# A change to a kernel

A Trainium2 kernel in raw Bass. Each change is traced through the code before it is run; then its result is given, and at the end why.

## The inputs

The reference program's inputs, by name, type and shape:

~~~text
x: float32 [12500, 64]
src: int32 [212500]
dst: int32 [212500]
edge_attr_16: float32 [212500, 16]
L0_gnn_enc_W: float32 [64, 64]
L0_gnn_enc_b: float32 [64]
L0_gnn_msg_W1: float32 [3, 144, 64]
L0_gnn_msg_b1: float32 [3, 64]
L0_gnn_msg_W2: float32 [3, 64, 64]
L0_gnn_msg_b2: float32 [3, 64]
L0_gnn_gru_Wih: float32 [3, 64, 192]
L0_gnn_gru_Whh: float32 [3, 64, 192]
L0_gnn_gru_bih: float32 [3, 192]
L0_gnn_gru_bhh: float32 [3, 192]
L0_gnn_ro_W1: float32 [64, 64]
L0_gnn_ro_b1: float32 [64]
L0_gnn_ro_W2: float32 [64, 64]
L0_gnn_ro_b2: float32 [64]
~~~

## The kernel

This version passes the check below. Parts that the changes do not touch are left out, as marked.

~~~python
import concourse.bass as bass
from concourse import mybir
from contextlib import ExitStack
F32 = mybir.dt.float32
BF16 = mybir.dt.bfloat16
I32 = mybir.dt.int32
U32 = mybir.dt.uint32
ALU = mybir.AluOpType
ACT = mybir.ActivationFunctionType
AX = mybir.AxisListType
LAYERS = 3
HID = 64
EDGE_DIM = 16
NODES = 12500
EDGES = 212500
EDGE_TILES = 8
STEP = EDGE_TILES * 128
STEPS = -(-EDGES // STEP)
WINDOW = 96
FEATS = WINDOW + EDGE_DIM
KEDGE = FEATS + 1
LOOP_STEPS = 8
LOOPS = STEPS // LOOP_STEPS
CHUNK = 468
CPART = CHUNK // 4
CHUNKS = -(-NODES // CHUNK)
LOOPED = CHUNKS - 1
HALF = LOOP_STEPS // 2
NPAD = CHUNKS * CHUNK
NWIN = NPAD + WINDOW
MAX_PASSES = NODES // WINDOW + 1
LAST_NODES = NODES - (CHUNKS - 1) * CHUNK
LAST_PARTS = -(-LAST_NODES // 8) * 2
NLAST = (CHUNKS - 1) * CHUNK + LAST_PARTS * 4
GATHER_SLOTS = LOOP_STEPS
LAST_EDGES = EDGES - (STEPS - 1) * STEP
LAST_TILES = -(-LAST_EDGES // 128)
LAST_ROWS = LAST_EDGES - (LAST_TILES - 1) * 128
SHORT = 16 * (EDGE_TILES - LAST_TILES)
CREDIT = GATHER_SLOTS
PAIRS = CHUNKS // 2
X_PIECES = [(0, 2), (2, 8), (8, 14), (14, 20), (20, CHUNKS)]
ENC_STORES = PAIRS + 1
RANGES_AFTER = 8
WEIGHTS = 15
ONES = 5
assert CHUNKS == 2 * PAIRS + 1 and LOOPED == LOOPS
GRU_OPS = 6
NORM_OPS = 9
EPS = 1e-5
def build(nc, io):
    with ExitStack() as ctx:
        def sb(name, shape, dt=F32):
            return ctx.enter_context(nc.sbuf_tensor(name, shape, dt))
        def sem(name):
            return ctx.enter_context(nc.semaphore(name))
        p_tab = [nc.dram_tensor(f"p_tab{l}", [NPAD, HID], F32).ap() for l in range(LAYERS)]
        q_tab = [nc.dram_tensor(f"q_tab{l}", [NWIN, HID], F32).ap() for l in range(LAYERS)]
# ... lines 59 to 61 left out
        stair_i = sb("stair_i", [1, STEPS], I32)
        stair = sb("stair", [1, STEPS])
        rungs_i = sb("rungs_i", [1, MAX_PASSES], I32)
        rungs = sb("rungs", [1, MAX_PASSES])
        enc_w = sb("enc_w", [128, HID])
        enc_b = sb("enc_b", [128, 1])
        enc_wt_b = sb("enc_wt_b", [128, HID + 1])
        enc_w1 = sb("enc_w1", [HID + 1, 2 * HID])
        w1_nodes = sb("w1_nodes", [128, LAYERS, 2 * HID])
        w2t_b2 = sb("w2t_b2", [HID, LAYERS, HID + 1])
        wih = sb("wih", [HID, LAYERS, 3 * HID])
        gate_w = sb("gate_w", [128, LAYERS, 4 * HID])
        sum_w = sb("sum_w", [HID + 1, LAYERS, 4 * HID])
        bias_zr = sb("bias_zr", [128, LAYERS])
# ... lines 76 to 83 left out
        units = sb("units", [STEPS // 2, 128])
        dst_i = sb("dst_i", [128, STEPS, EDGE_TILES], I32)
# ... lines 86 to 94 left out
        passes_f = sb("passes_f", [1, 1])
        late_n = sb("late_n", [1, 1])
        slow_f = sb("slow_f", [1, 1])
        flags = sb("flags", [1, 2], I32)
        state = sb("state", [128, NWIN])
        sums = sb("sums", [128, NWIN])
        idx = [sb(f"idx{h}", [128, HALF, EDGE_TILES], U32) for h in range(2)]
        p_src_all = sb("p_src", [128, GATHER_SLOTS, EDGE_TILES, HID])
        p_src = [p_src_all[:, s] for s in range(GATHER_SLOTS)]
        dst_steps = p_src_all[0:STEPS // 2, 0:4].rearrange("p s g f -> p (s g f)").bitcast(I32).rearrange("p (j e) -> p j e", j=2)
        hot_t = [sb(f"hot_t{s}", [128, EDGE_TILES, WINDOW], BF16) for s in range(2)]
        hot = [sb(f"hot{s}", [128, EDGE_TILES, WINDOW]) for s in range(2)]
        pick = [sb(f"pick{s}", [128, STEP]) for s in range(2)]
        source = sb("source", [128, LAYERS, 2, HID])
# ... lines 109 to 111 left out
        chunk_sum = sb("chunk_sum", [HID + 1, CHUNK])
        zr = sb("zr", [128, CHUNK])
        n_hi = sb("n_hi", [128, CHUNK])
        zdiff = sb("zdiff", [128, CHUNK])
        h_next = sb("h_next", [128, CHUNK])
        rn, npre, diff = n_hi[0:HID, :], zdiff[0:HID, :], h_next[0:HID, :]
        stage = [sb(f"stage{s}", [CPART, 2, 4, HID]) for s in range(2)]
        hid = sb("hid", [HID + 1, CHUNK])
        x_rows = sb("x_rows", [CPART, 4, HID])
        y = sb("y", [CPART, 4, HID])
        yc = sb("yc", [CPART, 4, HID])
        ysq = sb("ysq", [CPART, 4, HID])
        ysum = sb("ysum", [CPART, 4])
# ... lines 125 to 130 left out
        bank = [ctx.enter_context(nc.psum_tensor(f"bank{i}", [128, 512], F32)) for i in range(5)]
        iota_ps = bank[0][:, 0:WINDOW]
        sum_ps = bank[1]
        zr_ps, n_ps, pq_ps = bank[2], bank[3], bank[4]
        hott_ps = ctx.enter_context(nc.psum_tensor("hott_ps", [128, STEP], BF16))
        pre_ps = [ctx.enter_context(nc.psum_tensor(f"pre_ps{s}", [128, EDGE_TILES, HID], F32)) for s in range(2)]
        low_ps, high_ps = (pre_ps[s].rearrange("p g f -> p (g f)")[:, 0:STEPS] for s in range(2))
        consts = sem("consts")
        dst_in = sem("dst_in")
        steps_in = sem("steps_in")
        weights_in = sem("weights_in")
# ... lines 142 to 145 left out
        vw_ps = sem("vw_ps")
        vw_sb = sem("vw_sb")
        zero_rows = sem("zero_rows")
        zeroed = sem("zeroed")
        cleared = sem("cleared")
        sums_clear = sem("sums_clear")
        state_in = sem("state_in")
        bias_ready = sem("bias_ready")
        enc_in = sem("enc_in")
        ones_in = sem("ones_in")
        x_in = [sem(f"x_in{q}") for q in range(len(X_PIECES))]
        w1_ps = sem("w1_ps")
        w1_sb = sem("w1_sb")
        enc_projected = sem("enc_projected")
        enc_staged = sem("enc_staged")
        stored = [sem(f"stored{s}") for s in range(2)]
# ... lines 162 to 187 left out
        staged = sem("staged")
# ... lines 189 to 195 left out
        def done(k):
            return k + (CREDIT + 1)
        def slot_free(k, slots=2):
            return k + (CREDIT + 1 - slots)
        def single_free(k):
            return k + CREDIT
        def arrivals(k, s, each, slots=2):
            return (k - s) * (each // slots) + each
        def cols(c):
            return bass.ds(c * CHUNK, CHUNK)
        def before(l, c):
            return c + l * CHUNKS
        def stored_before(l, c):
            return 32 * (c + CHUNKS * l) + 16 * ENC_STORES
        def p_stored(eng, l):
            eng.wait_ge(stored[0], 16 * (ENC_STORES // 2) if l == 0 else 32 * CHUNKS * l + 16 * ENC_STORES)
            if l == 0:
                eng.wait_ge(stored[1], 16 * (ENC_STORES // 2))
        def q_stored(eng, l):
            eng.wait_ge(stored[0], 32 * CHUNKS * l + 16 * ENC_STORES)
            if l == 0:
                eng.wait_ge(stored[1], 16 * ENC_STORES)
        def enc_pair(i):
            return range(2 * i, min(2 * i + 2, CHUNKS))
        def enc_rows(table, i):
            rows = table.rearrange("(c p j) f -> p c (j f)", p=CPART, j=4)
            return rows[:, 2 * i:2 * i + len(enc_pair(i))]
        def settle(eng):
            eng.sem_inc(pace, 1)
        def load_flags(eng):
            eng.wait_ge(windows, 1)
            return (eng.value_load(flags[0:1, 0:1], min_val=1, max_val=MAX_PASSES),
                    eng.value_load(flags[0:1, 1:2], min_val=0, max_val=STEPS + MAX_PASSES))
        def run_layer(eng, l, passes, slow, lead=None, front=None, back=None, trail=None, chunk_begin=None,
                      chunk_stage=None, end_pass=None, end_passes=None):
            k0 = 0 if l == 0 else passes * (l * STEPS)
            last = k0 + passes * STEPS - 1
            def part(what, i, k, g, j):
                if what:
                    n = i * LOOP_STEPS + j
                    what(l, n, k + n, (g[0] + n, g[1]), j % GATHER_SLOTS)
            def round_of_steps(i, k, g, with_chunks, first=False, final=False):
                for j in range(LOOP_STEPS):
                    if j + 2 < LOOP_STEPS or not final:
                        part(lead, i, k, g, j + 2)
                    if j + 1 < LOOP_STEPS or not final:
                        part(front, i, k, g, j + 1)
                    if j or not first:
                        part(trail, i, k, g, j - 1)
                    if with_chunks and chunk_stage and final and j == LOOP_STEPS - 1:
                        chunk_begin(l, LOOPED)
                    part(back, i, k, g, j)
                    if with_chunks and chunk_stage:
                        if not final:
                            if j == 0:
                                chunk_begin(l, i - 1)
                            chunk_stage(l, j, i - 1, k + i * LOOP_STEPS - 1)
                        else:
                            half = j // HALF
                            if j % HALF == 0:
                                chunk_begin(l, i - 1 + half)
                            for stage_n in range(2 * (j % HALF), 2 * (j % HALF) + 2):
                                chunk_stage(l, stage_n, i - 1 + half, k + i * LOOP_STEPS + half * HALF - 1)
            def one_pass(k, g, with_chunks):
                part(lead, 0, k, g, 0)
                part(lead, 0, k, g, 1)
                part(front, 0, k, g, 0)
                round_of_steps(0, k, g, False, first=True)
                with eng.Fori(1, LOOPS - 1) as i:
                    round_of_steps(i, k, g, with_chunks)
                round_of_steps(LOOPS - 1, k, g, with_chunks, final=True)
                part(trail, LOOPS - 1, k, g, LOOP_STEPS - 1)
            with eng.If(slow == 0):
                one_pass(k0, (l * STEPS, l), True)
            with eng.Else():
                with eng.Fori(0, passes) as w:
                    one_pass(k0 + w * STEPS, (0, 0), False)
                    if end_pass:
                        end_pass(l, w, k0 + w * STEPS + (STEPS - 1))
                if end_passes:
                    end_passes(l)
                if chunk_stage:
                    with eng.Fori(0, LOOPED) as c:
                        chunk_begin(l, c)
                        for j in range(LOOP_STEPS):
                            chunk_stage(l, j, c, last)
                    chunk_begin(l, LOOPED)
            if chunk_stage:
                for j in range(LOOP_STEPS):
                    chunk_stage(l, j, LOOPED, last)
        def parts(c):
            return LAST_PARTS if isinstance(c, int) and c == CHUNKS - 1 else CPART
        def chunk_rows(table, c, n=CPART):
            rows = table.rearrange("(c p j) f -> c p j f", p=CPART, j=4)
            return rows[bass.ds(c, 1), 0:n].rearrange("o p j f -> (o p) j f")
        enc_ps_of = [pq_ps, sum_ps]
        def pq_view(ps, n=CPART):
            return ps[0:n, :].rearrange("p (j t f) -> p j t f", j=4, t=2)
        block = ctx.enter_context(nc.Block())
        @block.sync
        def _(sp):
            sp.dma_start(enc_wt_b[HID:128, :], io["enc_wt_b"]).then_inc(enc_in, 16)
            sp.dma_start(w1_nodes[HID:128], io["w1_nodes"]).then_inc(enc_in, 16)
            for q, (first, end) in enumerate(X_PIECES[:3]):
                piece = slice(first * CHUNK, end * CHUNK)
                sp.dma_start(sums[0:HID, piece], io["x_t"][:, piece]).then_inc(x_in[q], 16)
            def enc_store(table, n):
                sp.wait_ge(enc_staged, n + 1)
                settle(sp)
                width = len(enc_pair(n % ENC_STORES))
                sp.dma_start(enc_rows(table, n % ENC_STORES),
                             stage[n % 2][:, 0:width].rearrange("p c j f -> p c (j f)")).then_inc(stored[n % 2], 16)
            for n in range(ENC_STORES):
                enc_store(p_tab[0], n)
            sp.wait_ge(zeroed, 1)
            sp.dma_start(q_tab[0][NPAD:NWIN, :], zeros[0:WINDOW, 0:HID]).then_inc(zero_rows, 16)
            for n in range(ENC_STORES, 2 * ENC_STORES):
                enc_store(q_tab[0][0:NPAD, :], n)
            for l in range(1, LAYERS):
                sp.dma_start(q_tab[l][NLAST:NWIN, :].rearrange("(p j) f -> p j f", j=2),
                             zeros[0:(NWIN - NLAST) // 2, 0:2 * HID].rearrange("p (j f) -> p j f", j=2)).then_inc(zero_rows, 16)
            passes, slow = load_flags(sp)
            def lead(l, m, k, g, s):
                if s % HALF == 0:
                    h = s // HALF
                    sp.wait_ge(added, done(k) - (HALF + 1))
                    settle(sp)
                    sp.dma_start(idx[h][:], io["src"][:, bass.ds(m, HALF), :]).then_inc(idx_in[h], 16)
            def front(l, m, k, g, s):
                s = s % 2
                if isinstance(m, int) and m == 0:
                    q_stored(sp, l)
                sp.wait_ge(combined, slot_free(k))
                settle(sp)
                sp.dma_start(pick[s][WINDOW:FEATS, :], io["edge_t"][bass.ds(m, 1)].rearrange("o d e -> (o d) e")).then_inc(edge_in[s], 16)
                base = sp.value_load(base_i[0:1, bass.ds(m, 1)], min_val=0, max_val=NODES)
                sp.dma_start(source[0:WINDOW, l, s, :], q_tab[l][bass.ds(base, WINDOW), :]).then_inc(edge_in[s], 16)
            def end_pass(l, w, k):
                sp.sem_inc(pass_read, 1)
                sp.wait_ge(windows, (passes + 1) * l + w + 2)
                settle(sp)
            def end_passes(l):
                sp.wait_ge(windows, (passes + 1) * (l + 1) + 1)
                settle(sp)
            def chunk_begin(l, c):
                pass
            def chunk_stage(l, j, c, last):
                if l == LAYERS - 1 and j == 2:
                    sp.wait_ge(norm, c * NORM_OPS + 1)
                    settle(sp)
                    sp.dma_start(x_rows[0:parts(c)], chunk_rows(io["x_pad"], c, parts(c))).then_inc(xr_in, 16)
            sp.wait_ge(cleared, ONES)
            sp.wait_ge(zero_rows, 16 * LAYERS)
            for l in range(LAYERS):
                run_layer(sp, l, passes, slow, lead, front, None, None, chunk_begin, chunk_stage, end_pass, end_passes)
        @block.gpsimd
        def _(pool):
            nc.gpsimd.memset(ident[:], 1.0).then_inc(consts, 1)
            nc.gpsimd.iota(iota_i[:], pattern=[[1, WINDOW]], base=0, channel_multiplier=0)
            final = (LOOPS - 1) * LOOP_STEPS
            nc.gpsimd.iota(stair_i[:, 0:final], pattern=[[CHUNK, LOOPS - 1], [0, LOOP_STEPS]], base=0, channel_multiplier=0)
            nc.gpsimd.iota(stair_i[:, final:STEPS], pattern=[[CHUNK, 2], [0, HALF]], base=(LOOPS - 1) * CHUNK,
                           channel_multiplier=0)
            nc.gpsimd.iota(rungs_i[:], pattern=[[WINDOW, MAX_PASSES]], base=0, channel_multiplier=0)
            pool.wait_ge(consts, 1)
            nc.gpsimd.affine_select(out=ident[:], in_=ident[:], compare_op=ALU.is_equal, fill=0.0, base=0,
                                    pattern=[[-1, 128]], channel_multiplier=1).then_inc(consts, 1)
            pool.dma_start(enc_w[HID:128, :], io["enc_W"]).then_inc(weights_in, 16)
            pool.dma_start(enc_b[HID:128, :], io["enc_b"]).then_inc(weights_in, 16)
            pool.dma_start(w2t_b2[:], io["w2t_b2"]).then_inc(weights_in, 16)
            pool.dma_start(wih[:], io["wih"]).then_inc(weights_in, 16)
            pool.dma_start(bias_zr[:], io["bih"][0:128, :]).then_inc(weights_in, 16)
            pool.dma_start(bias_hzr[:], io["bhh"][0:128, :]).then_inc(weights_in, 16)
            pool.dma_start(bias_in[:], io["bih"][128:192, :]).then_inc(weights_in, 16)
            pool.dma_start(bias_hn[HID:128, :], io["bhh"][128:192, :]).then_inc(weights_in, 16)
            pool.dma_start(ro_w1[HID:128, :], io["ro_W1"]).then_inc(weights_in, 16)
            pool.dma_start(ro_b1[:], io["ro_b1"]).then_inc(weights_in, 16)
            pool.dma_start(ro_w2b[:], io["ro_w2b"]).then_inc(weights_in, 16)
            for s in range(2):
                pool.dma_start(source[WINDOW:KEDGE, :, s, :], io["w1_edge"]).then_inc(weights_in, 16)
            pool.wait_ge(setup, 1)
            pool.dma_start(gate_w[HID:128, :, 0:2 * HID], io["whh"][:, :, 0:2 * HID]).then_inc(weights_in, 16)
            pool.dma_start(gate_w[HID:128, :, 3 * HID:4 * HID], io["whh"][:, :, 2 * HID:3 * HID]).then_inc(weights_in, 16)
            pool.wait_ge(consts, 2)
            ones = (pick[0][WINDOW:128, :], msg[0][:], pick[1][WINDOW:128, :], msg[1][:], hid[HID:HID + 1, :])
            for n, rows in enumerate(ones):
                if n:
                    pool.wait_ge(cleared, n)
                nc.gpsimd.memset(rows, 1.0).then_inc(cleared, 1)
            passes, slow = load_flags(pool)
            def lead(l, m, k, g, s):
                h = s // HALF
                if s % HALF == 0:
                    pool.wait_ge(idx_in[h], arrivals(k, s, 16, LOOP_STEPS))
                pool.wait_ge(added, slot_free(k, GATHER_SLOTS))
                settle(pool)
                short = isinstance(m, int) and m == STEPS - 1
                for t in range(LAST_TILES if short else EDGE_TILES):
                    rows = LAST_ROWS if short and t == LAST_TILES - 1 else 128
                    pool.indirect_dma_start(
                        out=p_src[s][0:rows, t, :], out_offset=None, in_=p_tab[l][0:NODES, :],
                        in_offset=bass.IndirectOffsetOnAxis(ap=idx[h][0:rows, s % HALF, t:t + 1], axis=0)).then_inc(gathered[s], 16)
            def end_pass(l, w, k):
                pool.wait_ge(added, done(k))
                settle(pool)
                each = 16 * EDGE_TILES * STEPS // GATHER_SLOTS
                pool.inc_swdge_sem(gathered, [each] * (GATHER_SLOTS - 1) + [each - SHORT], mode="sub")
                pool.sem_inc(pass_read, 1)
            for l in range(LAYERS):
                p_stored(pool, l)
                run_layer(pool, l, passes, slow, lead, end_pass=end_pass)
        @block.tensor
        def _(pe):
            pe.sem_inc(flipped, CREDIT)
            pe.sem_inc(combined, CREDIT)
            pe.sem_inc(scattered, CREDIT)
            pe.sem_inc(projected, 1)
            pe.sem_inc(hid_ps, 1)
            pe.wait_ge(enc_in, 32)
            nc.tensor.matmul(zr_ps[0:HID + 1, 0:2 * HID], enc_wt_b[HID:128, :], w1_nodes[HID:128, 0, :],
                             start=True, stop=True).then_inc(w1_ps, 1)
            pe.wait_ge(w1_sb, 1)
            def enc_project(n):
                i, half = n % ENC_STORES, n // ENC_STORES
                if n >= 2:
                    pe.wait_ge(enc_staged, n - 1)
                for c in enc_pair(i):
                    xv = sums[0:HID + 1, cols(c)].rearrange("q (p j) -> q j p", j=4)
                    for j in range(4):
                        at = (c % 2 * 4 + j) * HID
                        last = nc.tensor.matmul(enc_ps_of[n % 2][0:CPART, at:at + HID], xv[:, j, :],
                                                enc_w1[:, half * HID:(half + 1) * HID], start=True, stop=True)
                last.then_inc(enc_projected, 1)
            pe.wait_ge(ones_in, 16)
            for n in range(ENC_STORES):
                for q, (first, end) in enumerate(X_PIECES):
                    if 2 * n == first:
                        pe.wait_ge(x_in[q], 16)
                if n == RANGES_AFTER:
                    pe.wait_ge(reduced, 1)
                    for k, ps in enumerate((low_ps, high_ps)):
                        last = nc.tensor.matmul(ps, units[:], spots[:, k, :], start=True, stop=True)
                    last.then_inc(ranges_ps, 1)
                enc_project(n)
            for n in range(ENC_STORES, 2 * ENC_STORES):
                enc_project(n)
            pe.wait_ge(weights_in, 16 * WEIGHTS)
            for l in range(LAYERS):
                if l:
                    pe.wait_ge(vw_sb, l)
                nc.tensor.matmul(zr_ps[0:HID + 1, 0:3 * HID], w2t_b2[:, l, :], wih[:, l, :], start=True, stop=True).then_inc(vw_ps, 1)
            pe.wait_ge(vw_sb, LAYERS)
            pe.wait_ge(cleared, ONES)
            pe.wait_ge(consts, 2)
            pe.wait_ge(enc_staged, 2 * ENC_STORES)
            passes, slow = load_flags(pe)
            def lead(l, m, k, g, s):
                s = s % 2
                pe.wait_ge(hot_t_ready, done(k))
                pe.wait_ge(pick_ready, single_free(k))
                for g in range(EDGE_TILES):
                    last = nc.tensor.transpose(hott_ps[0:WINDOW, g * 128:(g + 1) * 128], hot_t[s][:, g, :], ident[:])
                last.then_inc(flipped, 1)
            def front(l, m, k, g, s):
                s = s % 2
                pe.wait_ge(pick_ready, done(k))
                pe.wait_ge(edge_in[s], arrivals(k, s, 32))
                pe.wait_ge(added, slot_free(k))
                for g in range(EDGE_TILES):
                    last = nc.tensor.matmul(pre_ps[s][:, g, :], pick[s][0:KEDGE, g * 128:(g + 1) * 128],
                                            source[0:KEDGE, l, s, :], start=True, stop=True)
                last.then_inc(combined, 1)
            def back(l, m, k, g, s):
                s = s % 2
# ... lines 470 to 488 left out
            def chunk_stage(l, j, c, last):
# ... lines 490 to 495 left out
                if j == 3:
                    pe.wait_ge(gru, GRU_OPS * (n + 1) + 1)
                    if l < LAYERS - 1:
                        pe.wait_ge(staged, n + 1)
                        hn = h_next[:, 0:w].rearrange("q (p j) -> q j p", j=4)
                        for q in range(4):
                            end = nc.tensor.matmul(pq_ps[0:parts(c), q * 128:(q + 1) * 128], hn[HID:128, q, :],
                                                   w1_nodes[HID:128, l + 1, :], start=True, stop=True)
                        end.then_inc(projected, 1)
                    else:
                        settle(pe)
                        nc.tensor.matmul(zr_ps[0:HID, 0:w], ro_w1[HID:128, :], h_next[HID:128, 0:w],
                                         start=True, stop=True).then_inc(hid_ps, 1)
                if j == 4 and l == LAYERS - 1:
                    pe.wait_ge(hid_ready, c + 2)
                    pe.wait_ge(norm, c * NORM_OPS + 1)
                    hv = hid[:, 0:w].rearrange("q (p j) -> q j p", j=4)
                    for q in range(4):
                        end = nc.tensor.matmul(pq_ps[0:parts(c), q * HID:(q + 1) * HID], hv[:, q, :], ro_w2b[:],
                                               start=True, stop=True)
                    end.then_inc(y_ps, 1)
            for l in range(LAYERS):
                if l == LAYERS - 1:
                    pe.wait_ge(staged, CHUNKS * l + 1)
                run_layer(pe, l, passes, slow, lead, front, back, None, chunk_begin, chunk_stage)
        @block.scalar
        def _(act):
            act.dma_start(dst_steps, io["dst_steps"]).then_inc(steps_in, 16)
            act.dma_start(sums[HID:HID + 1, 0:NPAD], io["ones"]).then_inc(ones_in, 16)
            for q, (first, end) in list(enumerate(X_PIECES))[3:]:
                piece = slice(first * CHUNK, end * CHUNK)
                act.dma_start(sums[0:HID, piece], io["x_t"][:, piece]).then_inc(x_in[q], 16)
            act.dma_start(dst_i[:], io["dst"]).then_inc(dst_in, 16)
            act.wait_ge(w1_ps, 1)
            nc.scalar.copy(enc_w1[:], zr_ps[0:HID + 1, 0:2 * HID]).then_inc(w1_sb, 1)
            def enc_chunk(n):
                width = len(enc_pair(n % ENC_STORES))
                act.wait_ge(enc_projected, n + 1)
                if n >= 2:
                    act.wait_ge(stored[n % 2], 16 * (n // 2))
                nc.scalar.copy(stage[n % 2][:, 0:width],
                               enc_ps_of[n % 2][0:CPART, 0:width * 4 * HID].rearrange("p (c j f) -> p c j f", j=4, f=HID)).then_inc(enc_staged, 1)
            for n in range(ENC_STORES):
                enc_chunk(n)
            act.dma_start(state[HID:128, 0:NPAD], io["x_t"]).then_inc(state_in, 16)
            for n in range(ENC_STORES, 2 * ENC_STORES):
                enc_chunk(n)
            act.wait_ge(setup, 1)
            for l in range(LAYERS):
                act.wait_ge(vw_ps, l + 1)
                nc.scalar.copy(sum_w[:, l, 0:3 * HID], zr_ps[0:HID + 1, 0:3 * HID]).then_inc(vw_sb, 1)
            passes, slow = load_flags(act)
            act.wait_ge(cleared, ONES)
            act.wait_ge(bias_ready, 1)
            act.wait_ge(state_in, 16)
            for credit in (pick_ready, msg_ready):
# ... lines 552 to 555 left out
            def lead(l, m, k, g, s):
                s = s % 2
                act.wait_ge(flipped, done(k))
                act.wait_ge(combined, slot_free(k))
                nc.scalar.copy(pick[s][0:WINDOW, :], hott_ps[0:WINDOW, :]).then_inc(pick_ready, 1)
            def back(l, m, k, g, s):
                s = s % 2
                act.wait_ge(added, done(k))
                act.wait_ge(scattered, slot_free(k))
                nc.scalar.activation(msg[s][:, :, 0:HID], pre[s][:], ACT.Relu).then_inc(msg_ready, 1)
            def chunk_begin(l, c):
                n, w = before(l, c), 4 * parts(c)
                act.wait_ge(gru, n * GRU_OPS + 1)
                if l:
                    act.wait_ge(h_kept, CHUNKS * l + 1)
                settle(act)
                nc.scalar.copy(chunk[HID:128, 0:w], state[HID:128, bass.ds(c * CHUNK, w)]).then_inc(chunk_h_in, 1)
            def chunk_stage(l, j, c, last):
                n, w = before(l, c), 4 * parts(c)
                if j == 0:
                    act.wait_ge(summed, done(last))
                    settle(act)
                    nc.scalar.copy(chunk_sum[:, 0:w], sums[0:HID + 1, bass.ds(c * CHUNK, w)]).then_inc(chunk_in, 1)
                if j == 1:
                    act.wait_ge(gates_ps, n + 1)
                    nc.scalar.activation(zr[:, 0:w], zr_ps[:, 0:w], ACT.Sigmoid, bias=bias_zr[:, l:l + 1]).then_inc(zr_ready, 1)
                if j == 2:
                    act.wait_ge(gru, GRU_OPS * n + 4)
                    nc.scalar.activation(n_hi[HID:128, 0:w], npre[:, 0:w], ACT.Tanh, bias=bias_in[:, l:l + 1]).then_inc(n_ready, 1)
                if j == 3 and l < LAYERS - 1:
                    act.wait_ge(gru, GRU_OPS * (n + 1) + 1)
                    settle(act)
                    nc.scalar.copy(state[HID:128, bass.ds(c * CHUNK, w)], h_next[HID:128, 0:w]).then_inc(h_kept, 1)
                if j == 4 and l < LAYERS - 1:
                    act.wait_ge(projected, n + 2)
                    act.wait_ge(stored[0], stored_before(l, c))
                    nc.scalar.copy(stage[0][0:parts(c)].rearrange("p t j f -> p j t f"), pq_view(pq_ps, parts(c))).then_inc(staged, 1)
                    act.wait_ge(staged, n + 2)
                    act.dma_start(chunk_rows(p_tab[l + 1], c, parts(c)), stage[0][0:parts(c), 0]).then_inc(stored[0], 16)
                    act.dma_start(chunk_rows(q_tab[l + 1][0:NPAD, :], c, parts(c)), stage[0][0:parts(c), 1]).then_inc(stored[0], 16)
                if j == 4 and l == LAYERS - 1:
                    act.wait_ge(hid_ps, c + 2)
                    act.wait_ge(norm, c * NORM_OPS + 1)
                    nc.scalar.activation(hid[0:HID, 0:w], zr_ps[0:HID, 0:w], ACT.Relu, bias=ro_b1[:]).then_inc(hid_ready, 1)
                if j == 6 and l == LAYERS - 1:
                    act.wait_ge(norm, c * NORM_OPS + 8)
                    nc.scalar.activation(sd[0:parts(c)], veps[0:parts(c)], ACT.Sqrt).then_inc(sd_ready, 1)
                if j == 7 and l == LAYERS - 1:
                    act.wait_ge(norm, (c + 1) * NORM_OPS + 1)
                    if isinstance(c, int) and c == CHUNKS - 1:
                        whole = LAST_NODES // 64 * 16
                        rows = io["out"][c * CHUNK:NODES, :].rearrange("(p j) f -> p j f", j=4)
                        act.dma_start(rows[0:whole], y_out[0:whole]).then_inc(out_done, 16)
                        act.dma_start(rows[whole:], y_out[whole:LAST_NODES // 4]).then_inc(out_done, 16)
                    else:
                        act.dma_start(chunk_rows(io["out"][0:(CHUNKS - 1) * CHUNK, :], c), y_out[:]).then_inc(out_done, 16)
            for l in range(LAYERS):
                run_layer(act, l, passes, slow, lead, None, back, None, chunk_begin, chunk_stage)
            act.wait_ge(out_done, 16 * (CHUNKS + 2))
        @block.vector
        def _(dve):
            for credit in (hot_t_ready, hot_ready, added, summed):
                dve.sem_inc(credit, CREDIT)
            dve.sem_inc(gru, 1)
            dve.sem_inc(norm, 1)
            nc.vector.memset(zeros[:], 0.0).then_inc(zeroed, 1)
            nc.vector.memset(gate_w[:], 0.0)
            nc.vector.memset(sum_w[:], 0.0).then_inc(setup, 1)
            dve.wait_ge(consts, 2)
            nc.vector.memset(units[:], 1.0)
            dve.wait_ge(steps_in, 16)
            nc.vector.tensor_reduce(low_high[:, 0, :], dst_steps, AX.X, ALU.min)
            nc.vector.tensor_reduce(low_high[:, 1, :], dst_steps, AX.X, ALU.max).then_inc(extremes, 1)
            dve.wait_ge(extremes, 1)
            steps_on = ident[0:STEPS // 2, 0:STEPS // 2].unsqueeze(2).to_broadcast([STEPS // 2, STEPS // 2, 2])
            for k in range(2):
                last = nc.vector.tensor_tensor(spots[:, k, :].rearrange("p (i j) -> p i j", j=2), steps_on,
                                               low_high[:, k, :].unsqueeze(1).to_broadcast([STEPS // 2, STEPS // 2, 2]), ALU.mult)
            last.then_inc(reduced, 1)
            chain = [1]
            def link(op):
                chain[0] += 1
                op.then_inc(setup, 1)
                dve.wait_ge(setup, chain[0])
# ... lines 640 to 652 left out
            link(nc.vector.scalar_tensor_tensor(slow_f[:], passes_f[:], -1.0, late_n[:], ALU.add, ALU.add))
            nc.vector.tensor_copy(flags[0:1, 0:1], passes_f[:])
            nc.vector.tensor_copy(flags[0:1, 1:2], slow_f[:]).then_inc(windows, 1)
            dve.wait_ge(dst_in, 16)
            nc.vector.tensor_tensor(rel[:], dst_i[:], base_all[:].unsqueeze(2).to_broadcast([128, STEPS, EDGE_TILES]), ALU.subtract)
            dve.wait_ge(weights_in, 16 * WEIGHTS)
            nc.vector.tensor_tensor(bias_zr[:], bias_zr[:], bias_hzr[:], ALU.add).then_inc(bias_ready, 1)
            for i in range(ENC_STORES):
                dve.wait_ge(enc_projected, ENC_STORES + i + 1)
                end = NWIN if i == ENC_STORES - 1 else 2 * CHUNK * (i + 1)
                nc.vector.memset(sums[0:HID + 1, 2 * CHUNK * i:end], 0.0).then_inc(sums_clear, 1)
            dve.wait_ge(sums_clear, ENC_STORES)
            dve.wait_ge(bias_ready, 1)
            passes, slow = load_flags(dve)
            def rel_of(m):
                return rel[:, bass.ds(m, 1), :].rearrange("p o g -> p (o g)").unsqueeze(2).to_broadcast([128, EDGE_TILES, WINDOW])
            node = iota_ps.unsqueeze(1).to_broadcast([128, EDGE_TILES, WINDOW])
            def lead(l, m, k, g, s):
                s = s % 2
                dve.wait_ge(flipped, slot_free(k))
                nc.vector.tensor_tensor(hot_t[s][:], rel_of(m), node, ALU.is_equal).then_inc(hot_t_ready, 1)
            def front(l, m, k, g, s):
                s = s % 2
                dve.wait_ge(scattered, slot_free(k))
                nc.vector.tensor_tensor(hot[s][:], rel_of(m), node, ALU.is_equal).then_inc(hot_ready, 1)
            def back(l, m, k, g, s):
                r, s = s, s % 2
                g, shorts = g
                if isinstance(m, int) and m == STEPS - 1:
                    shorts += 1
                landed = arrivals(g, r, 16 * EDGE_TILES, GATHER_SLOTS)
                dve.wait_ge(gathered[r], landed - SHORT * shorts if r == GATHER_SLOTS - 1 else landed)
                dve.wait_ge(combined, done(k))
                dve.wait_ge(msg_ready, slot_free(k))
                nc.vector.tensor_tensor(pre[s][:], pre_ps[s][:], p_src[r][:], ALU.add).then_inc(added, 1)
            def trail(l, m, k, g, s):
                base = dve.value_load(base_i[0:1, bass.ds(m, 1)], min_val=0, max_val=NODES)
                dve.wait_ge(scattered, done(k))
                dve.wait_ge(summed, single_free(k))
                here = bass.ds(base, WINDOW)
                nc.vector.tensor_tensor(sums[0:HID + 1, here], sum_ps[0:HID + 1, 0:WINDOW], sums[0:HID + 1, here],
                                        ALU.add).then_inc(summed, 1)
# ... lines 695 to 703 left out
            def end_passes(l):
                nc.vector.tensor_tensor(rel[:], dst_i[:], base_all[:].unsqueeze(2).to_broadcast([128, STEPS, EDGE_TILES]), ALU.subtract)
                nc.vector.tensor_copy(start_f[:], base_f).then_inc(window_step, 1)
                nc.vector.tensor_scalar(base_i[:], base_f, float(NODES), None, ALU.min).then_inc(windows, 1)
                dve.wait_ge(windows, (passes + 1) * (l + 1) + 1)
                settle(dve)
            def chunk_begin(l, c):
                w = 4 * parts(c)
                if l == 0:
                    dve.wait_ge(enc_ps, c + 1)
                    nc.vector.tensor_scalar(chunk[HID:128, 0:w], n_ps[HID:128, 0:w], enc_b[HID:128, :], None,
                                            ALU.add).then_inc(enc_h, 1)
# ... lines 716 to 763 left out
            for l in range(LAYERS):
                if l:
                    dve.wait_ge(gru, GRU_OPS * CHUNKS * l + 1)
                run_layer(dve, l, passes, slow, lead, front, back, trail, chunk_begin, chunk_stage, end_pass, end_passes)
def kernel(**inputs):
# ... lines 769 to 772 left out
    padded = STEPS * STEP
    def pad(v, n, fill=0):
        out = np.full((n,) + v.shape[1:], fill, v.dtype)
        out[:len(v)] = v
        return out
    src = pad(a["src"], padded).reshape(STEPS, EDGE_TILES, 128)
    dst = pad(a["dst"], padded, NODES)
    edge = pad(a["edge_attr_16"], padded)
    x = pad(a["x"], NPAD)
    def gates(v):
        return v.reshape(v.shape[:-1] + (3, HID))[..., [1, 0, 2], :].reshape(v.shape)
    w1 = a["msg_W1"]
    arrays = {
        "x_t": x.T,
        "x_pad": x,
        "ones": np.ones((1, NPAD), np.float32),
        "src": src.transpose(2, 0, 1),
        "dst": dst.reshape(STEPS, EDGE_TILES, 128).transpose(2, 0, 1),
        "dst_steps": dst.reshape(STEPS // 2, 2, STEP),
        "edge_t": edge.reshape(STEPS, STEP, EDGE_DIM).transpose(0, 2, 1),
        "enc_W": a["enc_W"],
        "enc_wt_b": np.concatenate([a["enc_W"].T, a["enc_b"][:, None]], 1),
        "enc_b": a["enc_b"][:, None],
        "w1_nodes": np.concatenate([w1[:, :HID], w1[:, HID:2 * HID]], 2).transpose(1, 0, 2),
        "w1_edge": np.concatenate([w1[:, 2 * HID:], a["msg_b1"][:, None]], 1).transpose(1, 0, 2),
        "w2t_b2": np.concatenate([a["msg_W2"], a["msg_b2"][:, None]], 1).transpose(2, 0, 1),
        "wih": gates(a["gru_Wih"]).transpose(1, 0, 2),
        "whh": gates(a["gru_Whh"]).transpose(1, 0, 2),
# ... lines 801 to 807 left out
    io = {}
    for name, v in arrays.items():
# ... lines 810 to 813 left out
        io[name] = nc.dram_tensor(f"in_{name}", v.shape, dt, kind="ExternalInput").ap()
    io["out"] = nc.dram_tensor("out", (NODES, HID), F32, kind="ExternalOutput").ap()
# ... lines 816 to 819 left out
~~~

## The check

Each version is built for the chip and then run in the instruction-level simulator with its race detector on. The run must end, and the outputs must be finite and agree with the reference within bounds. A version can fail by a data race, a semaphore race, a deadlock, NaN or inf, wrong values, a read of memory that it has not written, or a refusal by the build. The simulator fills memory that was never written with NaN and refuses most reads of bytes that still belong to an earlier tile. The race detector takes semaphore waits and drains, with what follows from them, as order. Queue order serves between TensorE's matmuls and transposes, except in the row-tile case below; on another engine it does not order a compute instruction's write after an earlier compute instruction's read, whatever the distance. It also counts as data races, when nothing orders them, two engines on one PSUM bank and 32-partition quadrant, reads included; two matmuls from different row tiles of one tiling mode into one bank and quadrant; and two Pool instructions in which different Q7 cores both read or both write the same 16 partitions, the cores being counted from each operand's start partition. A wait on an engine's compute instruction covers its earlier compute instructions. Most reads of SBUF or PSUM bytes last written under another tensor's name are refused, padding included.

## Change 1, to the kernel above

~~~diff
--- before.py
+++ after.py
@@ -39,9 +39,9 @@
 SHORT = 16 * (EDGE_TILES - LAST_TILES)
 CREDIT = GATHER_SLOTS
 PAIRS = CHUNKS // 2
-X_PIECES = [(0, 2), (2, 8), (8, 14), (14, 20), (20, CHUNKS)]
-ENC_STORES = PAIRS + 1
-RANGES_AFTER = 8
+X_PIECES = [(0, 1), (1, 4), (4, 9), (9, 14)]
+ENC_PAIRS = PAIRS + 1
+RANGES_AFTER = 10
 WEIGHTS = 15
 ONES = 5
 assert CHUNKS == 2 * PAIRS + 1 and LOOPED == LOOPS
@@ -65,8 +65,9 @@
         rungs = sb("rungs", [1, MAX_PASSES])
         enc_w = sb("enc_w", [128, HID])
         enc_b = sb("enc_b", [128, 1])
-        enc_wt_b = sb("enc_wt_b", [128, HID + 1])
-        enc_w1 = sb("enc_w1", [HID + 1, 2 * HID])
+        enc_wt = sb("enc_wt", [128, 2, HID])
+        enc_w1 = sb("enc_w1", [128, 2, 2 * HID])
+        enc_b_last = sb("enc_b_last", [128, KEDGE])
         w1_nodes = sb("w1_nodes", [128, LAYERS, 2 * HID])
         w2t_b2 = sb("w2t_b2", [HID, LAYERS, HID + 1])
         wih = sb("wih", [HID, LAYERS, 3 * HID])
@@ -98,6 +99,7 @@
         flags = sb("flags", [1, 2], I32)
         state = sb("state", [128, NWIN])
         sums = sb("sums", [128, NWIN])
+        x_halves = sums[:, 0:ENC_PAIRS * CHUNK]
         idx = [sb(f"idx{h}", [128, HALF, EDGE_TILES], U32) for h in range(2)]
         p_src_all = sb("p_src", [128, GATHER_SLOTS, EDGE_TILES, HID])
         p_src = [p_src_all[:, s] for s in range(GATHER_SLOTS)]
@@ -115,7 +117,9 @@
         zdiff = sb("zdiff", [128, CHUNK])
         h_next = sb("h_next", [128, CHUNK])
         rn, npre, diff = n_hi[0:HID, :], zdiff[0:HID, :], h_next[0:HID, :]
-        stage = [sb(f"stage{s}", [CPART, 2, 4, HID]) for s in range(2)]
+        stage = sb("stage", [CPART, 2, 4, HID])
+        enc_stage = [p_src_all[0:CPART, 4 + 2 * s:6 + 2 * s].rearrange("p a g f -> p (a g f)").rearrange(
+            "p (h t j f) -> p h t j f", h=2, t=2, j=4) for s in range(2)]
         hid = sb("hid", [HID + 1, CHUNK])
         x_rows = sb("x_rows", [CPART, 4, HID])
         y = sb("y", [CPART, 4, HID])
@@ -151,8 +155,9 @@
         sums_clear = sem("sums_clear")
         state_in = sem("state_in")
         bias_ready = sem("bias_ready")
+        enc_bias_ps = sem("enc_bias_ps")
+        enc_bias = sem("enc_bias")
         enc_in = sem("enc_in")
-        ones_in = sem("ones_in")
         x_in = [sem(f"x_in{q}") for q in range(len(X_PIECES))]
         w1_ps = sem("w1_ps")
         w1_sb = sem("w1_sb")
@@ -206,20 +211,14 @@
         def before(l, c):
             return c + l * CHUNKS
         def stored_before(l, c):
-            return 32 * (c + CHUNKS * l) + 16 * ENC_STORES
-        def p_stored(eng, l):
-            eng.wait_ge(stored[0], 16 * (ENC_STORES // 2) if l == 0 else 32 * CHUNKS * l + 16 * ENC_STORES)
+            return 32 * (c + CHUNKS * l + ENC_PAIRS // 2)
+        def all_stored(eng, l):
+            eng.wait_ge(stored[0], 32 * (CHUNKS * l + ENC_PAIRS // 2))
             if l == 0:
-                eng.wait_ge(stored[1], 16 * (ENC_STORES // 2))
-        def q_stored(eng, l):
-            eng.wait_ge(stored[0], 32 * CHUNKS * l + 16 * ENC_STORES)
-            if l == 0:
-                eng.wait_ge(stored[1], 16 * ENC_STORES)
-        def enc_pair(i):
-            return range(2 * i, min(2 * i + 2, CHUNKS))
+                eng.wait_ge(stored[1], 32 * (ENC_PAIRS // 2))
         def enc_rows(table, i):
             rows = table.rearrange("(c p j) f -> p c (j f)", p=CPART, j=4)
-            return rows[:, 2 * i:2 * i + len(enc_pair(i))]
+            return rows[:, i::ENC_PAIRS]
         def settle(eng):
             eng.sem_inc(pace, 1)
         def load_flags(eng):
@@ -288,29 +287,26 @@
         def chunk_rows(table, c, n=CPART):
             rows = table.rearrange("(c p j) f -> c p j f", p=CPART, j=4)
             return rows[bass.ds(c, 1), 0:n].rearrange("o p j f -> (o p) j f")
-        enc_ps_of = [pq_ps, sum_ps]
+        enc_ps_of = [(sum_ps, zr_ps), (n_ps, pq_ps)]
         def pq_view(ps, n=CPART):
             return ps[0:n, :].rearrange("p (j t f) -> p j t f", j=4, t=2)
         block = ctx.enter_context(nc.Block())
         @block.sync
         def _(sp):
-            sp.dma_start(enc_wt_b[HID:128, :], io["enc_wt_b"]).then_inc(enc_in, 16)
+            sp.dma_start(enc_wt[HID:128], io["enc_wt"]).then_inc(enc_in, 16)
             sp.dma_start(w1_nodes[HID:128], io["w1_nodes"]).then_inc(enc_in, 16)
-            for q, (first, end) in enumerate(X_PIECES[:3]):
-                piece = slice(first * CHUNK, end * CHUNK)
-                sp.dma_start(sums[0:HID, piece], io["x_t"][:, piece]).then_inc(x_in[q], 16)
-            def enc_store(table, n):
-                sp.wait_ge(enc_staged, n + 1)
+            for q in (0, 2):
+                piece = slice(X_PIECES[q][0] * CHUNK, X_PIECES[q][1] * CHUNK)
+                sp.dma_start(x_halves[:, piece], io["x_halves"][:, piece]).then_inc(x_in[q], 16)
+            sp.dma_start(dst_i[:], io["dst"]).then_inc(dst_in, 16)
+            for i in range(ENC_PAIRS):
+                halves = 2 if i + ENC_PAIRS < CHUNKS else 1
+                sp.wait_ge(enc_staged, i + 1)
                 settle(sp)
-                width = len(enc_pair(n % ENC_STORES))
-                sp.dma_start(enc_rows(table, n % ENC_STORES),
-                             stage[n % 2][:, 0:width].rearrange("p c j f -> p c (j f)")).then_inc(stored[n % 2], 16)
-            for n in range(ENC_STORES):
-                enc_store(p_tab[0], n)
+                for t, table in enumerate((p_tab[0], q_tab[0][0:NPAD, :])):
+                    sp.dma_start(enc_rows(table, i), enc_stage[i % 2][:, 0:halves, t].rearrange("p h j f -> p h (j f)")).then_inc(stored[i % 2], 16)
             sp.wait_ge(zeroed, 1)
             sp.dma_start(q_tab[0][NPAD:NWIN, :], zeros[0:WINDOW, 0:HID]).then_inc(zero_rows, 16)
-            for n in range(ENC_STORES, 2 * ENC_STORES):
-                enc_store(q_tab[0][0:NPAD, :], n)
             for l in range(1, LAYERS):
                 sp.dma_start(q_tab[l][NLAST:NWIN, :].rearrange("(p j) f -> p j f", j=2),
                              zeros[0:(NWIN - NLAST) // 2, 0:2 * HID].rearrange("p (j f) -> p j f", j=2)).then_inc(zero_rows, 16)
@@ -324,7 +320,7 @@
             def front(l, m, k, g, s):
                 s = s % 2
                 if isinstance(m, int) and m == 0:
-                    q_stored(sp, l)
+                    all_stored(sp, l)
                 sp.wait_ge(combined, slot_free(k))
                 settle(sp)
                 sp.dma_start(pick[s][WINDOW:FEATS, :], io["edge_t"][bass.ds(m, 1)].rearrange("o d e -> (o d) e")).then_inc(edge_in[s], 16)
@@ -402,7 +398,7 @@
                 pool.inc_swdge_sem(gathered, [each] * (GATHER_SLOTS - 1) + [each - SHORT], mode="sub")
                 pool.sem_inc(pass_read, 1)
             for l in range(LAYERS):
-                p_stored(pool, l)
+                all_stored(pool, l)
                 run_layer(pool, l, passes, slow, lead, end_pass=end_pass)
         @block.tensor
         def _(pe):
@@ -412,33 +408,27 @@
             pe.sem_inc(projected, 1)
             pe.sem_inc(hid_ps, 1)
             pe.wait_ge(enc_in, 32)
-            nc.tensor.matmul(zr_ps[0:HID + 1, 0:2 * HID], enc_wt_b[HID:128, :], w1_nodes[HID:128, 0, :],
+            nc.tensor.matmul(pq_ps[:, 0:2 * HID], enc_wt[HID:128].rearrange("d h k -> d (h k)"), w1_nodes[HID:128, 0, :],
                              start=True, stop=True).then_inc(w1_ps, 1)
             pe.wait_ge(w1_sb, 1)
-            def enc_project(n):
-                i, half = n % ENC_STORES, n // ENC_STORES
-                if n >= 2:
-                    pe.wait_ge(enc_staged, n - 1)
-                for c in enc_pair(i):
-                    xv = sums[0:HID + 1, cols(c)].rearrange("q (p j) -> q j p", j=4)
-                    for j in range(4):
-                        at = (c % 2 * 4 + j) * HID
-                        last = nc.tensor.matmul(enc_ps_of[n % 2][0:CPART, at:at + HID], xv[:, j, :],
-                                                enc_w1[:, half * HID:(half + 1) * HID], start=True, stop=True)
-                last.then_inc(enc_projected, 1)
-            pe.wait_ge(ones_in, 16)
-            for n in range(ENC_STORES):
+            for i in range(ENC_PAIRS):
                 for q, (first, end) in enumerate(X_PIECES):
-                    if 2 * n == first:
+                    if i == first:
                         pe.wait_ge(x_in[q], 16)
-                if n == RANGES_AFTER:
+                if i == RANGES_AFTER:
                     pe.wait_ge(reduced, 1)
                     for k, ps in enumerate((low_ps, high_ps)):
                         last = nc.tensor.matmul(ps, units[:], spots[:, k, :], start=True, stop=True)
                     last.then_inc(ranges_ps, 1)
-                enc_project(n)
-            for n in range(ENC_STORES, 2 * ENC_STORES):
-                enc_project(n)
+                if i >= 2:
+                    pe.wait_ge(enc_staged, i - 1)
+                xv = x_halves[:, cols(i)].rearrange("q (p j) -> q j p", j=4)
+                for j in range(4):
+                    at = j % 2 * 4 * HID
+                    last = nc.tensor.matmul(enc_ps_of[i % 2][j // 2][0:CPART, at:at + 4 * HID], xv[:, j, :],
+                                            enc_w1[:].rearrange("q h n -> q (h n)"), start=True, stop=True)
+                last.then_inc(enc_projected, 1)
+            pe.wait_ge(enc_staged, ENC_PAIRS)
             pe.wait_ge(weights_in, 16 * WEIGHTS)
             for l in range(LAYERS):
                 if l:
@@ -447,7 +437,12 @@
             pe.wait_ge(vw_sb, LAYERS)
             pe.wait_ge(cleared, ONES)
             pe.wait_ge(consts, 2)
-            pe.wait_ge(enc_staged, 2 * ENC_STORES)
+            pe.wait_ge(bias_ready, 1)
+            for t in range(2):
+                last = nc.tensor.matmul(n_ps[0:KEDGE, 0:HID], enc_b_last[HID:128, :], w1_nodes[HID:128, 0, t * HID:(t + 1) * HID],
+                                        start=(t == 0), stop=(t == 1))
+            last.then_inc(enc_bias_ps, 1)
+            pe.wait_ge(enc_bias, 2)
             passes, slow = load_flags(pe)
             def lead(l, m, k, g, s):
                 s = s % 2
@@ -520,26 +515,25 @@
                 run_layer(pe, l, passes, slow, lead, front, back, None, chunk_begin, chunk_stage)
         @block.scalar
         def _(act):
+            for q in (1, 3):
+                piece = slice(X_PIECES[q][0] * CHUNK, X_PIECES[q][1] * CHUNK)
+                act.dma_start(x_halves[:, piece], io["x_halves"][:, piece]).then_inc(x_in[q], 16)
             act.dma_start(dst_steps, io["dst_steps"]).then_inc(steps_in, 16)
-            act.dma_start(sums[HID:HID + 1, 0:NPAD], io["ones"]).then_inc(ones_in, 16)
-            for q, (first, end) in list(enumerate(X_PIECES))[3:]:
-                piece = slice(first * CHUNK, end * CHUNK)
-                act.dma_start(sums[0:HID, piece], io["x_t"][:, piece]).then_inc(x_in[q], 16)
-            act.dma_start(dst_i[:], io["dst"]).then_inc(dst_in, 16)
             act.wait_ge(w1_ps, 1)
-            nc.scalar.copy(enc_w1[:], zr_ps[0:HID + 1, 0:2 * HID]).then_inc(w1_sb, 1)
-            def enc_chunk(n):
-                width = len(enc_pair(n % ENC_STORES))
-                act.wait_ge(enc_projected, n + 1)
-                if n >= 2:
-                    act.wait_ge(stored[n % 2], 16 * (n // 2))
-                nc.scalar.copy(stage[n % 2][:, 0:width],
-                               enc_ps_of[n % 2][0:CPART, 0:width * 4 * HID].rearrange("p (c j f) -> p c j f", j=4, f=HID)).then_inc(enc_staged, 1)
-            for n in range(ENC_STORES):
-                enc_chunk(n)
+            act.wait_ge(zeroed, 2)
+            for h in range(2):
+                half = slice(h * HID, (h + 1) * HID)
+                last = nc.scalar.copy(enc_w1[half, h, :], pq_ps[half, 0:2 * HID])
+            last.then_inc(w1_sb, 1)
+            for i in range(ENC_PAIRS):
+                act.wait_ge(enc_projected, i + 1)
+                if i >= 2:
+                    act.wait_ge(stored[i % 2], 32 * (i // 2))
+                for b, ps in enumerate(enc_ps_of[i % 2]):
+                    last = nc.scalar.copy(enc_stage[i % 2][:, :, :, 2 * b:2 * b + 2, :].rearrange("p h t j f -> p j h t f"),
+                                          ps[0:CPART, :].rearrange("p (j h t f) -> p j h t f", j=2, h=2, t=2))
+                last.then_inc(enc_staged, 1)
             act.dma_start(state[HID:128, 0:NPAD], io["x_t"]).then_inc(state_in, 16)
-            for n in range(ENC_STORES, 2 * ENC_STORES):
-                enc_chunk(n)
             act.wait_ge(setup, 1)
             for l in range(LAYERS):
                 act.wait_ge(vw_ps, l + 1)
@@ -589,10 +583,10 @@
                 if j == 4 and l < LAYERS - 1:
                     act.wait_ge(projected, n + 2)
                     act.wait_ge(stored[0], stored_before(l, c))
-                    nc.scalar.copy(stage[0][0:parts(c)].rearrange("p t j f -> p j t f"), pq_view(pq_ps, parts(c))).then_inc(staged, 1)
+                    nc.scalar.copy(stage[0:parts(c)].rearrange("p t j f -> p j t f"), pq_view(pq_ps, parts(c))).then_inc(staged, 1)
                     act.wait_ge(staged, n + 2)
-                    act.dma_start(chunk_rows(p_tab[l + 1], c, parts(c)), stage[0][0:parts(c), 0]).then_inc(stored[0], 16)
-                    act.dma_start(chunk_rows(q_tab[l + 1][0:NPAD, :], c, parts(c)), stage[0][0:parts(c), 1]).then_inc(stored[0], 16)
+                    act.dma_start(chunk_rows(p_tab[l + 1], c, parts(c)), stage[0:parts(c), 0]).then_inc(stored[0], 16)
+                    act.dma_start(chunk_rows(q_tab[l + 1][0:NPAD, :], c, parts(c)), stage[0:parts(c), 1]).then_inc(stored[0], 16)
                 if j == 4 and l == LAYERS - 1:
                     act.wait_ge(hid_ps, c + 2)
                     act.wait_ge(norm, c * NORM_OPS + 1)
@@ -621,8 +615,12 @@
             nc.vector.memset(zeros[:], 0.0).then_inc(zeroed, 1)
             nc.vector.memset(gate_w[:], 0.0)
             nc.vector.memset(sum_w[:], 0.0).then_inc(setup, 1)
+            nc.vector.memset(enc_w1[0:HID, 1, :], 0.0)
+            nc.vector.memset(enc_w1[HID:128, 0, :], 0.0).then_inc(zeroed, 1)
+            nc.vector.memset(enc_b_last[HID:128, :], 0.0).then_inc(enc_bias, 1)
+            nc.vector.memset(units[:], 1.0)
+            nc.vector.memset(sums[0:HID + 1, ENC_PAIRS * CHUNK:NWIN], 0.0).then_inc(sums_clear, 1)
             dve.wait_ge(consts, 2)
-            nc.vector.memset(units[:], 1.0)
             dve.wait_ge(steps_in, 16)
             nc.vector.tensor_reduce(low_high[:, 0, :], dst_steps, AX.X, ALU.min)
             nc.vector.tensor_reduce(low_high[:, 1, :], dst_steps, AX.X, ALU.max).then_inc(extremes, 1)
@@ -656,12 +654,17 @@
             dve.wait_ge(dst_in, 16)
             nc.vector.tensor_tensor(rel[:], dst_i[:], base_all[:].unsqueeze(2).to_broadcast([128, STEPS, EDGE_TILES]), ALU.subtract)
             dve.wait_ge(weights_in, 16 * WEIGHTS)
+            dve.wait_ge(enc_bias, 1)
+            nc.vector.tensor_copy(enc_b_last[HID:128, KEDGE - 1:KEDGE], enc_b[HID:128, :])
             nc.vector.tensor_tensor(bias_zr[:], bias_zr[:], bias_hzr[:], ALU.add).then_inc(bias_ready, 1)
-            for i in range(ENC_STORES):
-                dve.wait_ge(enc_projected, ENC_STORES + i + 1)
-                end = NWIN if i == ENC_STORES - 1 else 2 * CHUNK * (i + 1)
-                nc.vector.memset(sums[0:HID + 1, 2 * CHUNK * i:end], 0.0).then_inc(sums_clear, 1)
-            dve.wait_ge(sums_clear, ENC_STORES)
+            dve.wait_ge(enc_projected, ENC_PAIRS)
+            for i in range(2):
+                nc.vector.memset(sums[0:HID + 1, ENC_PAIRS // 2 * CHUNK * i:ENC_PAIRS // 2 * CHUNK * (i + 1)], 0.0).then_inc(sums_clear, 1)
+            dve.wait_ge(enc_bias_ps, 1)
+            for s in range(2):
+                last = nc.vector.tensor_tensor(source[WINDOW:KEDGE, 0, s, :], source[WINDOW:KEDGE, 0, s, :], n_ps[WINDOW:KEDGE, 0:HID], ALU.add)
+            last.then_inc(enc_bias, 1)
+            dve.wait_ge(sums_clear, 3)
             dve.wait_ge(bias_ready, 1)
             passes, slow = load_flags(dve)
             def rel_of(m):
@@ -785,13 +788,13 @@
     arrays = {
         "x_t": x.T,
         "x_pad": x,
-        "ones": np.ones((1, NPAD), np.float32),
+        "x_halves": np.concatenate([pad(x, 2 * ENC_PAIRS * CHUNK)[:ENC_PAIRS * CHUNK].T, pad(x, 2 * ENC_PAIRS * CHUNK)[ENC_PAIRS * CHUNK:].T], 0),
         "src": src.transpose(2, 0, 1),
         "dst": dst.reshape(STEPS, EDGE_TILES, 128).transpose(2, 0, 1),
         "dst_steps": dst.reshape(STEPS // 2, 2, STEP),
         "edge_t": edge.reshape(STEPS, STEP, EDGE_DIM).transpose(0, 2, 1),
         "enc_W": a["enc_W"],
-        "enc_wt_b": np.concatenate([a["enc_W"].T, a["enc_b"][:, None]], 1),
+        "enc_wt": np.stack([a["enc_W"].T, a["enc_W"].T], 1),
         "enc_b": a["enc_b"][:, None],
         "w1_nodes": np.concatenate([w1[:, :HID], w1[:, HID:2 * HID]], 2).transpose(1, 0, 2),
         "w1_edge": np.concatenate([w1[:, 2 * HID:], a["msg_b1"][:, None]], 1).transpose(1, 0, 2),
~~~

### Trace

1. Hunks in order.
 - Constants: X_PIECES becomes four ranges of paired chunks; ENC_STORES becomes ENC_PAIRS; RANGES_AFTER is 10.
 - SBUF: enc_wt_b and enc_w1 are replaced or reshaped, enc_b_last is new, x_halves is a view of `sums`, one `stage` remains, and enc_stage is a view of p_src slots 4 to 7.
 - Semaphores: enc_bias_ps and enc_bias are added; ones_in goes.
 - Helpers: stored_before, all_stored, enc_rows.
 - PSUM: encoder outputs use (sum_ps, zr_ps) and (n_ps, pq_ps).
 - SP: loads, dst_i and a paired store loop. Pool: all_stored.
 - PE: weight product in pq_ps, paired projection, bias product in n_ps.
 - ACT: loads, two weight copies, paired staging; `stage` loses its index.
 - DVE: new memsets, the enc_b_last column, clears of `sums`, an add into `source`.
 - Host: x_halves and enc_wt.

2. Sizes. STEPS = 208, CHUNKS = 27, PAIRS = 13, ENC_PAIRS = 14, NPAD = 12636, NWIN = 12732. x_halves is sums[:, 0:6552]. The host pads x to 13104 rows and stacks two transposed halves into [128, 6552]; chunk i is on partitions 0-63 and chunk i+14 on 64-127. Chunk 27 is zeros. The pieces cover 0-1, 1-4, 4-9, 9-14; SP loads q = 0, 2 and ACT q = 1, 3. PE waits for x_in[q] at i = 0, 1, 4, 9, so every column is written before its read, on all 128 partitions.

3. Combined weights. `enc_wt[HID:128]` viewed as d (h k) is [64, 128], and the product fills pq_ps[0:128, 0:128] with the same 64x128 block twice. ACT copies rows 0-63 to enc_w1[0:64, 0] and rows 64-127 to enc_w1[64:128, 1]. Are the off-diagonal blocks zero before PE reads them? DVE memsets enc_w1[0:64, 1] and [64:128, 0], the second raising `zeroed` to 2. ACT has `act.wait_ge(zeroed, 2)` before its copies, and w1_sb then carries both to PE. The block-diagonal operand is complete. SP's wait for zeroed >= 1 needs only the first increment, and both come from one engine.

4. Projection. For each j, out is [117, 256] at column j%2*256 of bank j//2, so four matmuls fill two banks of 512 columns. Columns run (j, h, t, f). The copy views ps as p j h t f with f = 64 and writes enc_stage at j = 2b, 2b+1 in the same dimension order. The destination steps are j 64, h 512, t 256, f 1: four free dimensions, of which h and t merge. The Trainium skill's SBUF page gives an operand a 4-D layout with the channel count apart, so this fits. The source is one bank.

5. Does staging alias live data? enc_stage[0] is slots 4-5 and enc_stage[1] slots 6-7: 1024 floats each, matching 2*2*4*64. dst_steps is slots 0-3 under the same tensor, so DVE's reductions see other bytes. Gathers write slots 4-7 only after `all_stored(pool, l)`, which at l = 0 demands stored[0] and stored[1] >= 224. The store loop gives each parity seven pairs of two DMAs, 7*32 = 224. Those DMAs have then finished reading; the overlap is closed.

6. Staging reuse. ACT at i = 2 waits stored[0] >= 32, exactly both stores of pair 0; at i = 7 stored[1] >= 96, the stores of 1, 3, 5; at i = 13 stored[1] >= 192, six pairs. No later store on that parity has been issued at those points, since it needs the enc_staged still to come, so no increment of another DMA can fill the count. PE at i = 2 waits enc_staged >= 1 and at i = 13 >= 12, so each pair of banks has been copied out by ACT before it is overwritten. pq_ps was read before w1_sb, which precedes i = 1.

7. DRAM rows. `rows[:, i::ENC_PAIRS]` takes chunks i and i+14 for i = 0 to 12, and chunk 13 alone at i = 13. `halves` is 2 for i <= 12 (26 < 27) and 1 at 13. Shapes agree at [117, halves, 256], and q_tab rows above NPAD come from the separate zeros store.

8. Later store counts. stored_before(0, 0) = 224, the encoder total; each chunk then adds 32 to stored[0], matching `32 * (c + CHUNKS * l + ENC_PAIRS // 2)`. For l = 1 all_stored wants 32*(27+7) = 1088 = 224 + 864. These agree.

9. Bias. The tables now lack the encoder bias, so does it reach layer 0? enc_b_last[64:128] is zeroed (enc_bias 1); DVE waits for 1 and for weights_in 240 (the pool issues 15 DMAs), then writes enc_b into column 112. The following add raises bias_ready, which covers that copy. PE waits bias_ready and accumulates two matmuls with start only at t = 0: row 112 is b·(Wp + Wq), rows 0 to 111 are zero. DVE adds n_ps[96:113] to source[96:113, 0, s] for both s. Row 112 of `source` meets the ones row of pick (partitions 96 on were set to 1, FEATS = 112). Each real edge therefore gets both bias terms once, as before. The input starts at partition 96 in both memories, and only one comes from PSUM.

10. Ordering around n_ps. Pair 13 used n_ps; PE's `pe.wait_ge(enc_staged, ENC_PAIRS)` precedes the bias matmul and also the vw matmuls into zr_ps. DVE reads after enc_bias_ps; PE then waits enc_bias >= 2 before any layer work in n_ps or read of `source`. Both enc_bias increments are DVE's and in order. SP's writes touch only source[0:96]. The two bias matmuls share one row tile (K on 64-127), and different tilings were separated by waits.

11. Clearing `sums`. The early memset covers [0:65, 6552:12732], disjoint from every x load. The late two cover 0-3276 and 3276-6552 after enc_projected 14, when PE has read everything and hence the loads have landed. sums_clear reaches 3, awaited before the trail accesses. Partitions 65-127 keep x, and the printed readers take 0:HID+1 only. The removed ones row goes with its ones_in wait.

12. Can the setup hang? DVE posts `reduced` on consts and steps_in only, so PE passes i = 10. ranges_ps feeds the chain to windows (partly left out). DVE posts bias_ready before its waits for enc_projected 14 and enc_bias_ps. PE before the bias product needs vw_sb (ACT, after setup), cleared and consts (Pool), none held by a later DVE step. Pool's weight loads need setup 1, posted early. No loop appears. The moved units memset still precedes `reduced`; dst_i on SP still raises dst_in.

13. Space and unseen parts. Per partition: stage -2048, enc_w1 +512, enc_wt +252, enc_b_last +452; a net reduction. Parts of back, chunk_begin, chunk_stage, end_pass and kernel are left out; nothing is inferred from them.

14. Weighing: no printed access lacks an order, no count disagrees, and the algebra is preserved. The riskiest access is encoder staging in p_src slots 4-7 under the gathers, closed by `all_stored(pool, l)`; next is the add into `source`, closed by `pe.wait_ge(enc_bias, 2)`. The residual risk is in how the builder takes the four-dimensional ACT copy and the stepped slice. The forecast is a pass.

Verdict before the run: it passes the check (chance of passing: 85 in 100).

### Result

The version passed the check.

## Why change 1 passed

A near version failed with a data race:

~~~text
PsumBankConflict: PSUM bank conflict (core 0): Activation READ(bank2) and the earlier PE WRITE(bank2) both use PSUM bank 2, partitions 0-31, and nothing orders them: the earlier instruction is PE instruction #60 and engine Activation is only synchronized with PE instructions through #55.
Prior Instruction I-8335 :  PE Matmult wait:S[weights_in]>=240 out=[dt.float32@bank2_set:[[512, 65], [1, 192]]] in=[dt.float32@wih_set:[[576, 64], [1, 192]], dt.float32@w2t_b2_set:[[195, 64], [1, 65]]] start_tensor_calc=True stop_tensor_calc=True tile_size=(64, 128) tile_position=(0, 0)  update:S[vw_ps]++1
[cut]
~~~

From that version to this one:

~~~diff
--- before.py
+++ after.py
@@ -429,4 +429,5 @@
                                             enc_w1[:].rearrange("q h n -> q (h n)"), start=True, stop=True)
                 last.then_inc(enc_projected, 1)
+            pe.wait_ge(enc_staged, ENC_PAIRS)
             pe.wait_ge(weights_in, 16 * WEIGHTS)
             for l in range(LAYERS):
@@ -437,5 +438,4 @@
             pe.wait_ge(cleared, ONES)
             pe.wait_ge(consts, 2)
-            pe.wait_ge(enc_staged, ENC_PAIRS)
             pe.wait_ge(bias_ready, 1)
             for t in range(2):
~~~

The easiest place to break is the reuse of `zr_ps` straight after the encoder. `enc_ps_of = [(sum_ps, zr_ps), (n_ps, pq_ps)]` puts even pairs in `zr_ps`, and the first `vw_ps` matmul writes there too. The loop's last wait, at i = 13, asks for `enc_staged` 12, which covers pairs 0 to 11. ACT's copy of pair 12 out of `zr_ps` can still be running, and `weights_in` says nothing about it. The added `pe.wait_ge(enc_staged, ENC_PAIRS)` before that matmul asks for 14 and closes this.

The near version has the wait only after the vw loop. Its message names Activation READ and PE WRITE on bank2, the write being the matmul that updates `vw_ps`. Counting matmuls, 1 + 13*4 + 2 = 55 ends pair 12 and 1 + 14*4 + 2 = 59 ends pair 13, so #60 is the first vw matmul. The read is likely pair 12's copy, since its `enc_projected` wait synchronizes ACT through #55.

The rule, from the PSUM skill page and the message, is that two engines may not use one bank and quadrant unordered. In the kernel before the change, `enc_ps_of = [pq_ps, sum_ps]` kept the encoder projections out of `zr_ps`, so a wait after the vw loop was enough.

On a chip. No chip run of this version is shown, and a pass in the simulator leaves that open.

The trace in hindsight. The forecast was right. Step 10 decided it: the `enc_staged` wait "also" precedes "the vw matmuls into zr_ps". It names pair 13 for `n_ps` but not pair 12, the pair at risk in `zr_ps`, and step 14 ranks two other accesses as riskiest.

Step 12 is false in two places. "DVE posts `reduced` on consts and steps_in only": DVE also waits for its own `extremes`, which does not hang. "Pool's weight loads need setup 1": only the two `gate_w` loads of the 15 follow that wait.

The result settles step 14's doubts about the four-dimensional ACT copy and the stepped slice. Step 11 rests on the printed readers of `sums`, and step 12 partly on the left-out chain to `windows`.

To carry over. When a change moves a phase's output into a PSUM bank that the next phase writes, check that the writer's wait counts the last copy out of that bank and stands before the first new matmul, since a rotating loop wait stops short of the final pairs.
